# A change to a kernel

A Trainium2 kernel in raw Bass. Each change is traced through the code before it is run; then its result is given, and at the end why.

## The inputs

The reference program's inputs, by name, type and shape:

~~~text
L0_attn_a_x: float32 [8, 512, 256]
L0_attn_a_Wq: float32 [256, 1024]
L0_attn_a_Wk: float32 [256, 2048]
L0_attn_a_Wv: float32 [256, 2048]
L0_attn_a_Wb: float32 [256, 16]
L0_attn_a_Wa: float32 [256, 8]
L0_attn_a_A_log: float32 [8]
L0_attn_a_dt_bias: float32 [8]
L0_attn_a_conv_q_w: float32 [1024, 1, 4]
L0_attn_a_conv_k_w: float32 [2048, 1, 4]
L0_attn_a_conv_v_w: float32 [2048, 1, 4]
L0_attn_a_Wg: float32 [256, 1024]
L0_attn_a_norm_w: float32 [128]
L0_attn_a_Wo: float32 [1024, 256]
L0_attn_b_Wq: float32 [256, 2048]
L0_attn_b_Wk: float32 [256, 512]
L0_attn_b_Wv: float32 [256, 512]
L0_attn_b_Wg: float32 [2048, 4]
L0_attn_b_Wd: float32 [512, 4]
L0_attn_b_Wo: float32 [2048, 256]
L0_ffn_W1: float32 [512, 256]
L0_ffn_b1: float32 [512]
L0_ffn_W2: float32 [512, 512]
L0_ffn_b2: float32 [512]
L0_ffn_W3: float32 [256, 512]
L0_ffn_b3: float32 [256]
~~~

## The kernel

This version passes the check below. Parts that the changes do not touch are left out, as marked.

~~~python
from contextlib import ExitStack
import numpy as np
import concourse.bass as bass
from concourse import mybir
ACT = mybir.ActivationFunctionType
ALU = mybir.AluOpType
F32 = mybir.dt.float32
F32R = mybir.dt.float32r
AX_X = mybir.AxisListType.X
P = 128
B, L, D = 8, 512, 256
KD = D // P
TT = L // P
H = 8
NJ = 2
C = 64
NC = L // C
CONV = 4
NAB = H * NJ + H
# ... lines 20 to 23 left out
HKV, G = 4, 4
UNREACHED = 1.0e28
LEVELS = (4, 5, 6)
SM = 1 << LEVELS[0]
NSM = NC * P // SM
CONSTS = {}
_at = 0
for _name, _width in (("ident", P), ("ones", P), ("le_rep", P), ("gt_rep", P), ("pick0", P), ("pick1", P),
# ... lines 32 to 37 left out
def constants():
# ... lines 39 to 43 left out
    put("ident", np.eye(P))
# ... lines 45 to 69 left out
class Chain:
    def __init__(self, eng, sem):
        self.eng, self.sem, self.n, self.base = eng, sem, 0, 0
    def link(self, ins):
        self.n += 1
        ins.then_inc(self.sem, 1)
        self.eng.wait_ge(self.sem, self.base + self.n)
    def mark(self, ins):
        self.n += 1
        ins.then_inc(self.sem, 1)
        return self.n
    def turn(self, base, n=0):
        self.base, self.n = base, n
def build_tables(nc, io, sems):
    BH = B * H
    with ExitStack() as ctx:
        def sb(name, shape, dtype=F32):
            return ctx.enter_context(nc.sbuf_tensor(name, shape, dtype))
        def ps(name, shape):
            return ctx.enter_context(nc.psum_tensor(name, shape, F32))
        const = sb("t_const", [P, NCONST])
        cc = {k: const[:, lo:hi] for k, (lo, hi) in CONSTS.items()}
        w_ab = sb("t_w_ab", [P, KD, NAB])
        heads = sb("t_heads", [C, 2 * H])
        x = [sb(f"t_x{i}", [P, TT, D]) for i in (0, 1)]
        xn = sb("t_xn", [P, TT, D])
        stats = sb("t_stats", [P, TT, 6])
        mv = sb("t_mv", [P, TT, 2])
        rstd = sb("t_rstd", [P, TT])
        eps = sb("t_eps", [P, 1])
        xT = [sb(f"t_xT{i}", [P, KD, L]) for i in (0, 1)]
# ... lines 101 to 105 left out
        a_rec = sb("t_a_rec", [C, BH, NC])
        z = sb("t_z", [C, BH, NC])
        z2 = sb("t_z2", [C, BH, NC])
        poly = sb("t_poly", [C, BH, NC])
        g = sb("t_g", [C, BH, NC])
        tab = sb("t_tab", [P, BH, 5, NC])
        x_hi, x_lo = ([sb(f"t_x_{n}{i}", [P, KD, L], F32R) for i in (0, 1)] for n in ("hi", "lo"))
        g_hi = sb("t_g_hi", [C, BH, NC], F32R)
        g_lo = sb("t_g_lo", [C, BH, NC])
        ab = sb("t_ab", [C, B, NC * NAB])
        start = sb("t_start", [P, 8])
        NQ = HKV * G
# ... lines 118 to 126 stand in the diff
        def columns(first):
            return ab[:].rearrange("p b (c n) -> p b n c", n=NAB)[:, :, first:first + H, :]
        block = ctx.enter_context(nc.Block())
        @block.sync
        def _(sp):
            sp.dma_start(x[0][:], io["x"][0].rearrange("(m p) d -> p m d", p=P)).then_inc(s["t_x0"], 16)
            sp.dma_start(const[:], io["consts"]).then_inc(s["t_const"], 16)
            sp.dma_start(w_ab[:], io["w_ab"].rearrange("(k p) n -> p k n", p=P)).then_inc(s["t_const"], 16)
            sp.dma_start(heads[:], io["head_ab"].partition_broadcast(C)).then_inc(s["t_const"], 16)
            def load_x(b, par):
                sp.dma_start(x[par][:], io["x"][bass.ds(b, 1)].rearrange("a (m p) d -> p (a m) d", p=P)).then_inc(s[f"t_x{par}"], 16)
            def store_rows(b, par):
                for i, piece in enumerate((x_hi, x_lo)):
# ... lines 140 to 146 stand in the diff
                store_rows(b, par)
            load_x(1, 1)
            with sp.Fori(0, B // 2 - 1) as pair:
                for par in (0, 1):
                    turn(pair * 2 + par, par, True)
            for to, name in ((wq, "wqT"), (wv, "wvT"), (wg, "wg"), (wd, "wd")):
                sp.dma_start(to[:], io[name].rearrange("(p n) d -> p n d", p=P)).then_inc(s["t_gw"], 16)
            for par in (0, 1):
                turn(B - 2 + par, par, False)
            store_rows(B, 1)
# ... lines 157 to 163 left out
            sp.dma_start(io["tab_d"][:, 0:BH, :], flat).then_inc(s["t_out0"], 16)
            sp.dma_start(io["tab_d"][:, BH:BH + 1, :], flat[:, 0:1, :]).then_inc(s["t_out0"], 16)
            sp.wait_ge(s["t_out0"], 32 * (B // 2) + 48 + 1)
            sp.wait_ge(s["t_out1"], 32 * (B // 2) + 32 + 1)
        @block.gpsimd
        def _(pool):
            nc.gpsimd.memset(eps[:], LN_EPS).then_inc(s["t_init"], 1)
            nc.gpsimd.memset(tab[:], 0.0).then_inc(s["t_init"], 1)
            for i, name in enumerate(("t_out0", "t_out1", "t_tr", "t_sig", "t_xlo")):
                nc.gpsimd.memset(start[:, i:i + 1], 0.0).then_inc(s[name], 1)
# ... lines 174 to 195 stand in the diff
                for first, w, v, many in ((0, wq, wg, NQ), (HKV, wv, wd, HKV)):
                    at = k * 2 * HKV + first
                    for n in range(many):
                        mm = nc.tensor.matmul(ps_ab[:, at:at + HKV], w[:, n, k * P:(k + 1) * P], v[:, n, :], start=(n == 0), stop=(n == many - 1))
            mm.then_inc(s["t_gm"], 1)
            pe.wait_ge(s["t_g"], 1)
            gf = g[:].rearrange("p h c -> p (h c)")
            n = BH * NC
            nc.tensor.matmul(ps_tab[:, 0, 0:n], cc["le_rep"][0:C], gf, start=True, stop=True)
            nc.tensor.matmul(ps_tab[:, 1, 0:n], cc["gt_rep"][0:C], gf, start=True, stop=True)
            nc.tensor.matmul(ps_tab[:, 2, 0:n], cc["ones"][0:C], gf, start=True, stop=True)
            nc.tensor.matmul(ps_tab[:, 3, 0:n], cc["pick0"][0:C], beta[:, 0].rearrange("p h c -> p (h c)"), start=True, stop=False)
            nc.tensor.matmul(ps_tab[:, 3, 0:n], cc["pick1"][0:C], beta[:, 1].rearrange("p h c -> p (h c)"),
                             start=False, stop=True).then_inc(s["t_sum"], 1)
        @block.scalar
        def _(act):
# ... lines 212 to 228 stand in the diff
            act.wait_ge(s["t_abs"], 1)
            nc.scalar.activation(a_exp[:], a_abs[:], ACT.Exp, scale=-1.0).then_inc(s["t_exp"], 1)
            act.wait_ge(s["t_gm"], 1)
            nc.scalar.activation(gd[:].rearrange("p k n -> p (k n)"), ps_ab[:, 0:KD * 2 * HKV], ACT.Copy).then_inc(s["t_gd"], 1)
            act.wait_ge(s["t_sum"], 1)
            v = [ps_tab[:, i, 0:BH * NC].rearrange("p (h c) -> p h c", c=NC) for i in range(4)]
            nc.scalar.activation(tab[:, :, 1, :], v[0], ACT.Exp).then_inc(s["t_dec"], 1)
            nc.scalar.activation(tab[:, :, 3, :], v[1], ACT.Exp).then_inc(s["t_dec"], 1)
            nc.scalar.activation(tab[:, :, 2, :], v[2], ACT.Exp).then_inc(s["t_dec"], 1)
            nc.scalar.activation(tab[:, :, 0, :], v[3], ACT.Copy).then_inc(s["t_dec"], 1)
# ... lines 239 to 270 stand in the diff
            ch.link(V.tensor_scalar(beta[:], beta[:], 2.0, None, ALU.mult))
            ch.link(V.tensor_tensor(by_batch(a_in[:]), columns(NJ * H), per_head(heads[:, 0:H]), ALU.add))
            V.scalar_tensor_tensor(out=a_abs[:], in0=a_in[:], scalar=-1.0, in1=a_in[:], op0=ALU.mult, op1=ALU.max).then_inc(s["t_abs"], 1)
            dve.wait_ge(s["t_exp"], 1)
            ch.link(V.tensor_scalar(a_den[:], a_exp[:], 2.0, None, ALU.add))
            ch.link(V.reciprocal(a_rec[:], a_den[:]))
            ch.link(V.tensor_tensor(z[:], a_exp[:], a_rec[:], ALU.mult))
            ch.link(V.tensor_tensor(z2[:], z[:], z[:], ALU.mult))
            ch.link(V.tensor_scalar(poly[:], z2[:], 2.0 / 17, 2.0 / 15, ALU.mult, ALU.add))
            for n in (13, 11, 9, 7, 5, 3, 1):
                ch.link(V.tensor_tensor(poly[:], poly[:], z2[:], ALU.mult))
                ch.link(V.tensor_scalar(poly[:], poly[:], 2.0 / n, None, ALU.add))
            ch.link(V.tensor_tensor(poly[:], poly[:], z[:], ALU.mult))
            ch.link(V.scalar_tensor_tensor(out=poly[:], in0=a_in[:], scalar=0.0, in1=poly[:], op0=ALU.max, op1=ALU.add))
            ch.link(V.tensor_scalar(poly[:], poly[:], -1.0, None, ALU.mult))
# ... lines 286 to 288 left out
            ch.link(V.tensor_copy(g_hi[:], g[:]))
            V.tensor_tensor(g_lo[:], g[:], g_hi[:], ALU.subtract).then_inc(s["t_glo"], 1)
            ch.link(V.tensor_copy(tab[0:C, :, 4, :], g_hi[:]))
            V.scalar_tensor_tensor(out=tab[:, :, 1, :], in0=tab[:, :, 1, :], scalar=-1.0, in1=tab[:, :, 0, :],
                                   op0=ALU.mult, op1=ALU.mult).then_inc(s["t_tab"], 1)
T_SEMS = ["t_const", "t_x0", "t_x1", "t_xT", "t_out0", "t_out1", "t_tab", "t_init", "t_xn", "t_tr", "t_ab", "t_g", "t_sum", "t_A",
          "t_mv", "t_std", "t_sig", "t_beta", "t_abs", "t_exp", "t_dec", "t_dve", "t_xlo", "t_xhi", "t_glo", "t_move", "t_gw", "t_gm", "t_gd"]
K0, K1, V0, V1, QB, GB = range(6)
NB = 6
def delta_rule(nc, io, sems):
    with ExitStack() as ctx:
        def sb(name, shape, dtype=F32):
            return ctx.enter_context(nc.sbuf_tensor(name, shape, dtype))
        def ps(name, shape):
            return ctx.enter_context(nc.psum_tensor(name, shape, F32))
        def some(n, name, shape, dtype=F32):
            return [sb(f"{name}{i}", shape, dtype) for i in range(n)]
        HC = NC // 2
        QN = 4
        const = sb("g_const", [P, NCONST])
        cc = {k: const[:, lo:hi] for k, (lo, hi) in CONSTS.items()}
        levels = cc["levels"].rearrange("p (l n) -> p l n", l=len(LEVELS))
        norm_w = sb("g_norm_w", [P, 1])
        x_hi, x_lo = (sb(f"g_x_{i}", [P, KD, L], F32R) for i in ("hi", "lo"))
# ... lines 313 to 340 left out
        S = some(2, "g_S", [P, P])
# ... lines 342 to 345 left out
        on = sb("g_on", [P, TT, P])
# ... lines 347 to 352 left out
        lev = [ps(f"g_lev{i}", [P, HC, P]) for i in (0, 1)]
        r = [ps(f"g_r{i}", [P, L]) for i in range(4)]
        chn = ps("g_chn", [P, TT, P])
        ob = ps("g_ob", [P, TT, P])
# ... lines 357 to 374 left out
        def own_half(m):
            ap = m[:, :, 0:C]
            return bass.AP(tensor=ap.tensor, offset=ap.offset, ap=[list(ap.ap[0]), [2 * P, NC // 2], [P + C, 2], [1, C]])
        pairs = lambda t: t.rearrange("p (i e) n -> p i e n", e=2)
        def chunks_of(name):
            ap = io[name]
            return bass.AP(tensor=ap.tensor, offset=ap.offset, ap=[[P, P], [P * P + P, NC], [1, P]])
        def blocks_of(name):
            ap = io[name]
            return bass.AP(tensor=ap.tensor, offset=ap.offset, ap=[[SM * P + SM, NSM], [P, SM], [1, SM]])
# ... lines 385 to 398 left out
        def _(sp):
            sp.dma_start(const[:], io["consts"]).then_inc(s["d_const"], 16)
            sp.dma_start(norm_w[:], io["norm_w"]).then_inc(s["d_const"], 16)
            def store(u):
                sp.wait_ge(s["d_oT"], u + 1)
                sp.dma_start(io["oT_d"][bass.ds(u, 1)].rearrange("a p l -> p (a l)"), oT[:]).then_inc(s["d_store"], 16)
            def rows(b):
                for i, piece in enumerate((x_hi, x_lo)):
                    sp.dma_start(piece[:].rearrange("p k l -> p (k l)").bitcast(F32),
                                 io["xs_d"][bass.ds(b, 1), i:i + 1].rearrange("a i p n -> p (a i n)")).then_inc(s["d_x"], 16)
            def tables(u, par):
                sp.dma_start(tab[par][:].rearrange("p k c -> p (k c)"), io["tab_d"][:, bass.ds(u, 1), :].rearrange("p a k -> p (a k)")).then_inc(s[f"d_tab{par}"], 16)
# ... lines 411 to 414 left out
            def turn(u, q, pair, b, hp):
                par = q % 2
                store(u)
                sp.wait_ge(s["d_bv"], 2 * u + 2)
                tables(u + 1, 1 - par)
                sp.wait_ge(s["d_conv"], 5 * u + 1)
                tap_rows(hp * QN + q + 1, 1 - par)
                sp.wait_ge(s["d_L"], 2 * u + 4)
                sp.dma_start(chunks_of("lower_d"), Lm[par][:]).then_inc(s["d_Ls"], 16)
                sp.wait_ge(s["d_Ls"], 16 * u + 16)
                sp.dma_start(small[:], blocks_of("lower_d")).then_inc(s["d_D"], 16)
                if hp * QN + q == H - 1:
                    sp.wait_ge(s["d_proj"], NB * u + NB + 1)
                    rows(b + 1)
                sp.wait_ge(s["d_X"], u + 1)
                for i, name in enumerate(("low_d", "upp_d")):
                    sp.dma_start(blocks_of(name), inv[:, i]).then_inc(s["d_XT"], 16)
                sp.wait_ge(s["d_wlo"], u + 2)
                weights(hp * QN + q + 2)
                sp.wait_ge(s["d_un"], NL2 * u + NL2)
                sp.wait_ge(s["d_XT"], 32 * u + 32)
                sp.dma_start(T[:], chunks_of("low_d")).then_inc(s["d_TU"], 16)
                sp.wait_ge(s["d_u"], NC * u + NC)
                sp.dma_start(U[par][:], chunks_of("upp_d")).then_inc(s["d_TU"], 16)
# ... lines 439 to 445 left out
            for name in ("low_d", "upp_d"):
                ap = io[name]
                zeros = bv[0][:].rearrange("p c n -> p (c n)")
                sp.dma_start(bass.AP(tensor=ap.tensor, offset=ap.offset, ap=[[NC * P, P], [1, NC * P]]), zeros).then_inc(s["d_blank"], 16)
                sp.dma_start(bass.AP(tensor=ap.tensor, offset=ap.offset + NC * P * P, ap=[[NC, P], [1, NC]]), zeros[:, 0:NC]).then_inc(s["d_blank"], 16)
# ... lines 451 to 460 left out
        def _(pe):
            M = nc.tensor
            ident = cc["ident"]
# ... lines 464 to 709 left out
        def _(act):
            A = nc.scalar.activation
# ... lines 712 to 717 left out
            def first_tap(u, par, n):
                act.wait_ge(s["d_silu"], 5 * u + TURN[n] + 1)
                act.wait_ge(s["d_proj"], NB * u + 1 + TURN[n] + 1)
                A(conv[TURN[n] % 2][:], BANK[n][:], ACT.Copy, scale=taps[par][:, n, CONV - 1:CONV]).then_inc(s["d_tap"], 1)
            def copy_u(u, c):
                act.wait_ge(s["d_u"], NC * u + c + 1)
                A(us[:], chn[:, 1, :], ACT.Copy).then_inc(s["d_us"], 1)
            def copy_T(u, li, hf):
                act.wait_ge(s["d_T"], NT2 * u + 2 * li + hf + 1)
                if li == NLV - 2:
                    A(half(T, hf)[0:C, :, 0:C], lev[hf][0:C, :, 0:C], ACT.Copy).then_inc(s["d_Tc"], 1)
                else:
                    A(blk(half(T, hf), LEVELS[li], 0), blk(lev[hf][:], LEVELS[li], 0), ACT.Copy).then_inc(s["d_Tc"], 1)
# ... lines 731 to 739 left out
            def squares(u, hf):
                act.wait_ge(s["d_ktr"], 2 * u + 1 + hf)
                for c in range(hf * HC, (hf + 1) * HC):
                    ins = A(sq[:, c, :], by_chunk(ktr_b[hf])[:, c - hf * HC, :], ACT.Square, accum_out=ss[:, c:c + 1])
                ins.then_inc(s["d_ksq"], 1)
            def turn(u, q, pair=None, b=None, hp=None, own=True, inverse=True):
# ... lines 746 to 783 left out
                if own:
                    act.wait_ge(s["d_rk2"], u + 1)
                    A(rk[:], rk2[:], ACT.Sqrt).then_inc(s["d_rk"], 1)
# ... lines 787 to 792 left out
                A(osd[:], oden[:], ACT.Sqrt).then_inc(s["d_osd"], 1)
                if own:
                    act.wait_ge(s["d_qtr"], u + 1)
                    for m in range(TT):
                        ins = A(sqq[:, m, :], by_chunk(qtr_b)[:, m, :], ACT.Square, accum_out=ssq[:, m:m + 1])
                    ins.then_inc(s["d_qsq"], 1)
                    act.wait_ge(s[f"d_w{1 - par}"], 16 * (pair + par) + 16)
# ... lines 800 to 802 left out
            A(w_hi[0][:], w_raw[:], ACT.Copy).then_inc(s["d_whi"], 1)
# ... lines 804 to 813 left out
        def _(dve):
            V = nc.vector
            ch = Chain(dve, s["d_dve"])
            PER, PRE = 14, 1
            LAST = 2
            def convolve(u, par, n, first, last):
                y, x = conv[TURN[n] % 2], BANK[n]
                for k in range(first, last):
# ... lines 822 to 826 left out
                    ins = V.scalar_tensor_tensor(out=y[:, k:L], in0=x[:, 0:L - k], scalar=tap, in1=y[:, k:L], op0=ALU.mult, op1=ALU.add)
                    if k < CONV - 1:
                        conv_link[0] = ch.mark(ins)
                    else:
                        ins.then_inc(s["d_conv"], 1)
# ... lines 832 to 842 left out
            def lev_add(u, o, li, hf):
# ... lines 844 to 846 left out
                if li < NLV - 1:
                    for r in BLOCKS[l]:
                        to = half(U[o], hf)[r, :, r.start + (1 << l):r.stop]
                        ins = V.tensor_tensor(to, to, lev[hf][r, :, 0:1 << l], ALU.add)
                    ins.then_inc(s["d_U"], 1)
# ... lines 852 to 858 left out
            def chain_S(u, q, c):
                dve.wait_ge(s["d_ds"], (NC - 1) * u + c + 1)
                if c == 0:
                    ins = V.tensor_copy(S[1][:], chn[:, 2, :])
                else:
                    ins = V.scalar_tensor_tensor(out=S[(c + 1) % 2][:], in0=S[c % 2][:], scalar=ctab[(q + 2) % QN][:, 1, c:c + 1], in1=chn[:, 2, :],
                                                 op0=ALU.mult, op1=ALU.add)
                ins.then_inc(s["d_S"], 1)
            def lower(u, par, hf):
# ... lines 868 to 870 left out
                V.tensor_tensor(half(Lm[par], hf).rearrange("p c (t j) -> p c t j", j=NJ), gram_b[hf][:].rearrange("p c (t j) -> p c t j", j=NJ),
                                half(dm, hf).unsqueeze(3).to_broadcast([P, HC, C, NJ]), ALU.mult).then_inc(s["d_L"], 1)
# ... lines 873 to 875 left out
            def turn(u, q, pair=None, b=None, hp=None, own=True, inverse=True, base=None):
# ... lines 877 to 898 left out
                if own:
# ... lines 900 to 902 left out
                    V.reciprocal(rk2[:], ss[:]).then_inc(s["d_rk2"], 1)
                chain_R(u, q, 3)
                if own:
                    convolve(u, par, QB, 3, 4)
                    dve.wait_ge(s[f"d_tab{par}"], 16 * pair + 16)
# ... lines 908 to 956 left out
                V.tensor_tensor(on[:], ob[:], orec[:].unsqueeze(2).to_broadcast([P, TT, P]), ALU.mult).then_inc(s["d_on"], 1)
# ... lines 958 to 960 left out
                if own:
                    dve.wait_ge(s[f"d_w{1 - par}"], 16 * (pair + par) + 16)
# ... lines 963 to 988 left out
        def _(pool):
            G = nc.gpsimd
            ch = Chain(pool, s["d_sub"])
            STEPS = 2 * (SM - 2) + 2
            def sums(u, pair, par):
                pool.wait_ge(s[f"d_tab{par}"], 16 * pair + 16)
                g = tab[par][:, 4, :].unsqueeze(2).to_broadcast([P, NC, C])
                G.tensor_tensor(gsum[:, 0], g, cc["le"].unsqueeze(1).to_broadcast([P, NC, C]), ALU.mult)
                G.tensor_tensor(gsum[:, 1], g, cc["gt"].unsqueeze(1).to_broadcast([P, NC, C]), ALU.mult).then_inc(s["d_gm"], 1)
            def split_w(u, par):
# ... lines 999 to 1004 left out
                G.tensor_tensor(lo, raw, hi, ALU.subtract).then_inc(s["d_wlo"], 1)
            def substitute(u):
                pool.wait_ge(s["d_D"], 16 * u + 16)
                for k in range(1, SM - 1):
                    shape = [NSM, SM - 1 - k, k]
                    rest = small[:, k + 1:SM, 0:k]
# ... lines 1011 to 1017 left out
            def turn(u, q, pair, b, hp):
                par = q % 2
                ch.turn(u * STEPS)
                bc = lambda a: a.unsqueeze(2).to_broadcast([P, NC, C])
                pool.wait_ge(s["d_exp"], 3 * u + 2)
                G.tensor_tensor(dmt[par][:], dmt[par][:], cc["reach"].unsqueeze(1).to_broadcast([P, NC, C]), ALU.mult).then_inc(s["d_dp"], 1)
                pool.wait_ge(s["d_exp"], 3 * u + 3)
                sums(u + 1, pair + par, 1 - par)
                pool.wait_ge(s["d_rk2"], u + 1)
                ch.link(G.tensor_tensor(bk2[:], tab[par][:, 0, :], rk2[:], ALU.mult))
                G.tensor_tensor(dm[:], dm[:], bc(bk2[:]), ALU.mult).then_inc(s["d_dp"], 1)
                G.tensor_tensor(ctab[q][:, 0, :], tab[par][:, 1, :], rk2[:], ALU.mult)
                G.tensor_tensor(ctab[q][:, 1, :], tab[par][:, 2, :], cc["ones"][:, 0:NC], ALU.mult)
                split_w(u + 1, 1 - par)
                substitute(u)
                pool.wait_ge(s["d_silu"], 5 * u + 6)
                pool.wait_ge(s["d_o"], u + 3)
                span = lambda t: t[:].rearrange("p (i e n) -> p i e n", e=2, n=C)
                G.tensor_tensor(own_half(qg[par]), span(qT), span(gam[par]), ALU.mult).then_inc(s["d_qg"], 1)
                assert ch.n == STEPS
# ... lines 1038 to 1042 left out
            G.tensor_tensor(w_lo[0][:], w_raw[:], w_hi[0][:], ALU.subtract).then_inc(s["d_wlo"], 1)
# ... lines 1044 to 1058 left out
def feed_forward(nc, io, sems, p, src, dst, delta_out):
    with ExitStack() as ctx:
        def sb(name, shape, dtype=F32):
            return ctx.enter_context(nc.sbuf_tensor(f"{p}_{name}", shape, dtype))
        def ps(name, shape):
            return ctx.enter_context(nc.psum_tensor(f"{p}_{name}", shape, F32))
# ... lines 1065 to 1067 left out
        ident = sb("ident", [P, P])
# ... lines 1069 to 1079 left out
        xn = sb("xn", [P, TT, D])
        stats, mv, rstd, eps = sb("stats", [P, TT, 6]), sb("mv", [P, TT, 2]), sb("rstd", [P, TT]), sb("eps", [P, 1])
        mark, start = sb("mark", [P, 1]), sb("start", [P, 1])
        x_hi, x_lo = parts("xT", [P, KD, L])
# ... lines 1084 to 1104 left out
        def _(sp):
            def load(b, par):
                sp.dma_start(x[par][:], rows(io[src][bass.ds(b, 1)])).then_inc(s[f"x{par}"], 16)
            def load_heads(b):
                sp.dma_start(oT[:], io["oT_d"][bass.ds(b * H + 3, H)].rearrange("h p l -> p h l")).then_inc(s["oT"], 16)
            def store(b, par):
                sp.wait_ge(s["y"], 2 * b + 3)
                sp.dma_start(rows(io[dst][bass.ds(b, 1)]), xb[par][:]).then_inc(s[f"out{par}"], 16)
# ... lines 1113 to 1120 left out
            sp.dma_start(ident[:], io["consts"][:, CONSTS["ident"][0]:CONSTS["ident"][1]]).then_inc(s["id"], 16)
            sp.dma_start(raw_1[:].rearrange("p (k n) -> p k n", k=KD), rows_of("w1T")).then_inc(s["w1_in"], 16)
            sp.dma_start(b1[:], io["b1"]).then_inc(s["bias"], 16)
            sp.dma_start(b2[:], io["b2"]).then_inc(s["bias"], 16)
            sp.dma_start(b3[:], io["b3"].partition_broadcast(P)).then_inc(s["bias"], 16)
# ... lines 1126 to 1133 left out
            def turn(b, par, first, more):
                if more == 2:
                    sp.wait_ge(s["xb"], b + 1)
                    sp.wait_ge(s["xn"], b + 1)
                    load(b + 2, par)
                    if delta_out:
                        sp.wait_ge(s["o_lo"], H * b + 2 * H)
                        load_heads(b + 2)
                if not first:
                    store(b - 1, 1 - par)
# ... lines 1144 to 1148 left out
        def _(pe):
# ... lines 1150 to 1166 left out
            def turn_rows(b):
                pe.wait_ge(s["xn"], b + 1)
                for k in range(KD):
                    for m in range(TT):
                        mm = M.transpose(xps[k][:, m * P:(m + 1) * P], xn[:, m, k * P:(k + 1) * P], ident[:])
                    mm.then_inc(s["tr"], 1)
            def layer_one(b, first):
                pe.wait_ge(s["x_hi"], KD * b + KD)
                pe.wait_ge(s["x_lo"], KD * b + KD)
                for n in range(N1):
# ... lines 1177 to 1179 left out
                    product(hid[n][:], [(w1[0][:, k, at], w1[1][:, k, at], x_hi[:, k, :], x_lo[:, k, :]) for k in range(KD)]).then_inc(s["l1"], 1)
# ... lines 1181 to 1192 left out
            def turn(b, par, first, more):
                if first:
                    pe.wait_ge(s["w_lo"], READY["w1_in"])
                layer_one(b, first)
                if first:
                    pe.wait_ge(s["w_lo"], READY["w3_in"])
                else:
                    layer_three(b - 1)
                if more and delta_out:
                    project_out(b + 1, first)
                pe.wait_ge(s["h1_lo"], N1 * b + N1)
                for n in range(N2):
                    if more and n == N2 - 1:
                        turn_rows(b + 1)
                    layer_two(n)
# ... lines 1208 to 1215 left out
        def _(act):
            A = nc.scalar.activation
            def norm(b):
                act.wait_ge(s["mv"], b + 1)
                A(rstd[:], mv[:, :, 1], ACT.Sqrt, bias=eps[:]).then_inc(s["std"], 1)
            def columns(b):
                for k in range(KD):
                    act.wait_ge(s["tr"], KD * b + k + 1)
                    A(x_hi[:, k, :], xps[k][:], ACT.Copy).then_inc(s["x_hi"], 1)
            def heads(b, hs_):
                for h in hs_:
                    A(o_hi[:, h, :], oT[:, h, :], ACT.Copy).then_inc(s["o_hi"], 1)
            def relu(b, n, bias, done, free, first, sem):
                act.wait_ge(s[done], 4 * b + n + 1)
                if not first:
                    act.wait_ge(s[free[0]], 4 * b + free[1] + n + 1)
                A(hs[:, n, :], hid[n][:], ACT.Relu, bias=bias[:, n:n + 1]).then_inc(s[sem], 1)
            def high(b, n, hi, have, sem):
                act.wait_ge(s[have], 4 * b + n + 1)
                A(hi[:, n, :], hs[:, n, :], ACT.Copy).then_inc(s[sem], 1)
# ... lines 1236 to 1238 left out
            def turn(b, par, first, more):
                for n in range(N1):
                    relu(b, n, b1, "l1", ("h2_lo", -4), first, "h1")
                    high(b, n, h1_hi, "h1", "h1_hi")
                split = delta_out and more == 2
                if split:
                    act.wait_ge(s["oT"], 16 * b + 48)
                    act.wait_ge(s["wo"], 2 * b + 4)
                    heads(b + 2, (0, 1))
                if more:
                    norm(b + 1)
                second(b, 0)
                if split:
                    heads(b + 2, (2, 3))
                second(b, 1)
                if split:
                    heads(b + 2, (4, 5))
                second(b, 2)
                if split:
                    heads(b + 2, (6, 7))
                if more:
                    columns(b + 1)
                second(b, 3)
            act.wait_ge(s["eps"], 1)
            def split(i):
                pair, raw, name = weights[i]
                act.wait_ge(s[name], 16)
                A(flat(pair[0]), raw[:, 0:pair[0].shape[1] * pair[0].shape[2]], ACT.Copy).then_inc(s["w_hi"], 1)
# ... lines 1267 to 1278 left out
            act.wait_ge(s["bias"], 48)
# ... lines 1280 to 1286 left out
        def _(dve):
            V = nc.vector
            ch = Chain(dve, s["dve"])
            ADD = 2 if delta_out else 0
            PER = TT + 1 + TT + ADD
            def norm(b, par):
# ... lines 1293 to 1302 left out
                for m in range(TT):
                    ins = V.bn_aggr(mv[:, m, :], stats[:, m, :])
                ins.then_inc(s["mv"], 1)
# ... lines 1306 to 1309 left out
                V.memset(mark[:], 0.0).then_inc(s["xn"], 1)
                assert ch.n == PER
            def columns(b):
                for k in range(KD):
                    dve.wait_ge(s["x_hi"], KD * b + k + 1)
                    V.tensor_tensor(x_lo[:, k, :], xps[k][:], x_hi[:, k, :], ALU.subtract).then_inc(s["x_lo"], 1)
            def low(b, n, hi, lo, have, sem):
                dve.wait_ge(s[have], 4 * b + n + 1)
                V.tensor_tensor(lo[:, n, :], hs[:, n, :], hi[:, n, :], ALU.subtract).then_inc(s[sem], 1)
            def heads(b, hs_):
                for h in hs_:
                    dve.wait_ge(s["o_hi"], H * b + h + 1)
                    V.tensor_tensor(o_lo[:, h, :], oT[:, h, :], o_hi[:, h, :], ALU.subtract).then_inc(s["o_lo"], 1)
# ... lines 1323 to 1328 left out
            def turn(b, par, first, more):
                second = lambda n: low(b, n, h2_hi, h2_lo, "h2_hi", "h2_lo")
                split = delta_out and more == 2
                for n in range(N1):
                    low(b, n, h1_hi, h1_lo, "h1_hi", "h1_lo")
                if not first:
                    result(b - 1, 1 - par)
                if more:
                    norm(b + 1, 1 - par)
                if split:
                    heads(b + 2, (0, 1, 2, 3))
                second(0)
                if split:
                    heads(b + 2, (4, 5))
                second(1)
                if split:
                    heads(b + 2, (6, 7))
                second(2)
                if more:
                    columns(b + 1)
                second(3)
            def split(i):
                pair, raw, _ = weights[i]
                dve.wait_ge(s["w_hi"], i + 1)
                V.tensor_tensor(flat(pair[1]), raw[:, 0:pair[0].shape[1] * pair[0].shape[2]], flat(pair[0]), ALU.subtract).then_inc(s["w_lo"], 1)
            dve.wait_ge(s["eps"], 1)
# ... lines 1355 to 1370 left out
        def _(pool):
            G = nc.gpsimd
            G.memset(eps[:], LN_EPS).then_inc(s["eps"], 1)
            G.memset(start[:], 0.0).then_inc(s["y"], 1)
            def keep(b, par, first):
# ... lines 1376 to 1378 left out
                G.tensor_tensor(xb[par][:], x[par][:], b3[:].unsqueeze(1).to_broadcast([P, TT, D]), ALU.add).then_inc(s["xb"], 1)
            def turn(b, par, first, more):
                if more:
                    keep(b + 1, 1 - par, first)
            pool.wait_ge(s["bias"], 48)
# ... lines 1384 to 1388 left out
def attention(nc, io, sems, src, dst):
    with ExitStack() as ctx:
        def sb(name, shape, dtype=F32):
            return ctx.enter_context(nc.sbuf_tensor(f"a_{name}", shape, dtype))
        def ps(name, shape):
            return ctx.enter_context(nc.psum_tensor(f"a_{name}", shape, F32))
# ... lines 1395 to 1398 left out
        cc = {k: const[:, lo:hi] for k, (lo, hi) in CONSTS.items()}
        ident = cc["ident"]
# ... lines 1401 to 1411 left out
        xl, x, xn = sb("xl", [P, TT, D]), two("x", [P, TT, D]), sb("xn", [P, TT, D])
        stats, mv, rstd, eps = sb("stats", [P, TT, 6]), sb("mv", [P, TT, 2]), sb("rstd", [P, TT]), sb("eps", [P, 1])
        mark, spare, start = sb("mark", [P, TT]), sb("spare", [P, 1]), sb("start", [P, 1])
        x_hi, x_lo = two("x_hi", [P, KD, L], F32R), two("x_lo", [P, KD, L], F32R)
# ... lines 1416 to 1418 left out
        bias = two("bias", [P, TT, L])
# ... lines 1420 to 1447 left out
        def _(sp):
            rows = lambda ap: ap.rearrange("a (m p) d -> p (a m) d", p=P)
            def load_norm(b):
                sp.dma_start(xl[:], rows(io[src][bass.ds(b, 1)])).then_inc(s["xl"], 16)
            def load_x(b, bp):
                sp.dma_start(x[bp][:], rows(io[src][bass.ds(b, 1)])).then_inc(s[f"x{bp}"], 16)
# ... lines 1454 to 1457 left out
            def spread(b, bp):
                ap = io["keep_d"]
                sp.dma_start(bass.AP(tensor=ap.tensor, offset=ap.offset, ap=[[1, P], [P, HKV * TT]]), keep[:].rearrange("p n m -> p (n m)"), allow_slow_non_contiguous=True).then_inc(s["kept"], 16)
                sp.wait_ge(s["kept"], 16 * b + 16)
                sp.dma_start(kb[bp][:].rearrange("p n l -> p (n l)"), ap.partition_broadcast(P)).then_inc(s[f"kb{bp}"], 16)
            def store(b, bp):
                sp.wait_ge(s["xadd"], 2 * HKV * b + 2 * HKV)
                sp.dma_start(rows(io[dst][bass.ds(b, 1)]), x[bp][:]).then_inc(s[f"out{bp}"], 16)
# ... lines 1466 to 1477 left out
            def turn(b, bp, n, t, begin, more):
                if more or n < 2:
                    sp.wait_ge(s["w_lo"], t + 2)
                    load_w((n + 2) % HKV)
                if not (isinstance(t, int) and t < 2):
                    sp.wait_ge(s["y"], 2 * t - 2)
                load_wo(n, n % 2)
                head = isinstance(b, int) and b == 0
                if n == 0 and more:
                    sp.wait_ge(s["xn"], b + 1)
                    load_norm(b + 1)
                if n == 1:
                    if not head:
                        store(b - 1, 1 - bp)
                if n == 2 and more:
                    if not head:
                        sp.wait_ge(s[f"out{1 - bp}"], 8 * b + 8 * bp)
                        load_x(b + 1, 1 - bp)
                    sp.wait_ge(s["keep"], b + 2)
                    if not head:
                        sp.wait_ge(s["bp"], HKV * b)
                        sp.wait_ge(s["bd"], HKV * b)
                    else:
                        sp.wait_ge(s["wv_lo"], 1)
                    spread(b + 1, 1 - bp)
# ... lines 1503 to 1508 left out
        def _(pe):
# ... lines 1510 to 1521 left out
            def gate_rows(bp):
                for m in range(TT):
                    at = slice(m * P, (m + 1) * P)
                    mm = product(gates[:, m, :], [(x_hi[bp][:, k, at], x_lo[bp][:, k, at], gd_hi[:, k, :], gd_lo[:, k, :]) for k in range(KD)])
                mm.then_inc(s["gt"], 1)
            def value_rows(bp, m):
                at = slice(m * P, (m + 1) * P)
                product(pb[:], [(x_hi[bp][:, k, at], x_lo[bp][:, k, at], wv_hi[:, k, :], wv_lo[:, k, :]) for k in range(KD)]).then_inc(s["vp"], 1)
# ... lines 1530 to 1587 left out
            def turn(b, bp, n, t, begin, more):
# ... lines 1589 to 1605 left out
                elif n == 2:
                    pe.wait_ge(s["x_lo"], KD * b + 2 * KD)
# ... lines 1608 to 1703 left out
        def _(act):
            A = nc.scalar.activation
# ... lines 1706 to 1736 left out
            def turn(b, bp, n, t, begin, more):
                here, there = n % 2, 1 - n % 2
                nxt = more or n < HKV - 1
                exps(t, 1, (0, 1))
                query(t, 2)
                exps(t, 1, (2, 3))
                evac(t, 0)
                if nxt:
                    key(t + 1, there)
                if n == 1 and more:
                    columns(b + 1, 1 - bp, 0, pb)
                elif n == 3 and more:
                    value_rows(b + 1, 1 - bp, 2)
                if n == 2 and more:
                    gate(b + 1)
                exps(t, 2, (0, 1))
                query(t, 3)
                exps(t, 2, (2, 3))
                evac(t, 1)
                if n == 0 and more:
                    norm(b + 1)
                exps(t, 3, (0, 1))
                if nxt:
                    query(t + 1, 0)
                exps(t, 3, (2, 3))
                evac(t, 2)
                if more or n < 2:
                    split_w(t + 2, here)
                if n >= 2 and more:
                    value_rows(b + 1, 1 - bp, 0 if n == 2 else 3)
                if nxt:
                    exps(t + 1, 0, (0, 1))
                    query(t + 1, 1)
                    exps(t + 1, 0, (2, 3))
                evac(t, 3)
                if n == 1 and more:
                    columns(b + 1, 1 - bp, 1, pb)
                if n == 2 and more:
                    value_rows(b + 1, 1 - bp, 1)
# ... lines 1776 to 1792 left out
        def _(dve):
# ... lines 1794 to 1796 left out
            PER, PRO = 3 * G, 7
            def stats_of(b):
                pch.turn(b * PRO)
                dve.wait_ge(s["xl"], 16 * b + 16)
                for m in range(TT):
                    ins = V.bn_stats(stats[:, m, :], xl[:, m, :])
                pch.link(ins)
                V.memset(spare[:], 0.0)
                for m in range(TT):
                    ins = V.bn_aggr(mv[:, m, :], stats[:, m, :])
                ins.then_inc(s["mv"], 1)
            def scale_rows(b):
# ... lines 1809 to 1811 left out
                for m in range(TT):
                    ins = V.tensor_scalar(xn[:, m, :], xl[:, m, :], mv[:, m, 0:1], rstd[:, m:m + 1], ALU.subtract, ALU.mult)
# ... lines 1814 to 1816 left out
                V.tensor_tensor(x_lo[bp][:, k, :], bank[:], x_hi[bp][:, k, :], ALU.subtract).then_inc(s["x_lo"], 1)
# ... lines 1818 to 1875 left out
            def normalise(t, g):
# ... lines 1877 to 1881 left out
                for i in range(TT):
                    ins = V.tensor_scalar(pr[g % 2][:, i, 0:width(i)], pr[g % 2][:, i, 0:width(i)], rec[:, i:i + 1], None, ALU.mult)
# ... lines 1884 to 1979 left out
        def _(pool):
# ... lines 1981 to 1988 left out
            def spread(tp_, n, bp, count):
                pool.wait_ge(s[f"kb{bp}"], count)
                for i in range(1, TT):
                    ins = Gp.tensor_tensor(bias[tp_][:, i:i + 1, 0:i * P], kb[bp][:, n:n + 1, 0:i * P], zero.to_broadcast([P, 1, i * P]), ALU.add)
# ... lines 1993 to 1997 left out
                Gp.tensor_tensor(dg[:], cc["ident"].unsqueeze(1).to_broadcast([P, TAIL, P]), fl[:].unsqueeze(2).to_broadcast([P, TAIL, P]),
                                 ALU.mult).then_inc(s["dg"], 1)
            def turn(b, bp, n, t, begin, more):
                nxt = more or n < HKV - 1
                nb = 1 - bp if n == HKV - 1 else bp
                diagonals(t)
                if nxt:
                    if not begin:
                        pool.wait_ge(s["lg"], G * TT * t)
                    spread(1 - n % 2, (n + 1) % HKV, nb, 8 * b - 8 * bp + 16 if n < HKV - 1 else 8 * b + 8 * bp + 16)
# ... lines 2008 to 2079 left out
~~~

## The check

Each version is built for the chip and then run in the instruction-level simulator with its race detector on. The run must end, and the outputs must be finite and agree with the reference within bounds. A version can fail by a data race, a semaphore race, a deadlock, NaN or inf, wrong values, a read of memory that it has not written, or a refusal by the build. The simulator fills memory that was never written with NaN and refuses most reads of bytes that still belong to an earlier tile.

## Change 1, to the kernel above

~~~diff
--- before.py
+++ after.py
@@ -118,9 +118,9 @@
         wq, wv = sb("t_wq", [P, NQ, D]), sb("t_wv", [P, HKV, D])
         wg, wd = sb("t_wg", [P, NQ, HKV]), sb("t_wd", [P, HKV, HKV])
         gd = sb("t_gd", [P, KD, 2 * HKV])
-        ps_x = ps("t_ps_x", [P, 2, L])
         ps_ab = ps("t_ps_ab", [P, 512])
         ps_tab = ps("t_ps_tab", [P, 4, 512])
+        ps_x = [ps("t_ps_x", [P, 2, L]), ps_tab[:, 0:2, :]]
         by_batch = lambda t: t.rearrange("p (b h) c -> p b h c", b=B)
         per_head = lambda t: t.unsqueeze(1).unsqueeze(3).to_broadcast([C, B, H, NC])
         s = sems
@@ -140,7 +140,7 @@
                     sp.dma_start(io["xs_d"][bass.ds(b, 1), i:i + 1].rearrange("a i p n -> p (a i n)"),
                                  piece[par][:].rearrange("p k l -> p (k l)").bitcast(F32)).then_inc(s[f"t_out{par}"], 16)
             def turn(b, par, more):
-                sp.wait_ge(s["t_xT"], b + 1)
+                sp.wait_ge(s["t_xn"], b + 1)
                 if more:
                     load_x(b + 2, par)
                 sp.wait_ge(s["t_xlo"], b + 2)
@@ -174,22 +174,31 @@
         @block.tensor
         def _(pe):
             pe.wait_ge(s["t_const"], 48)
-            with pe.Fori(0, B // 2) as pair:
+            def turn_rows(b, par, free=True):
+                pe.wait_ge(s["t_xn"], b + 1)
+                if free:
+                    pe.wait_ge(s["t_xlo"], b)
+                for k in range(KD):
+                    for m in range(TT):
+                        mm = nc.tensor.transpose(ps_x[par][:, k, m * P:(m + 1) * P], xn[:, m, k * P:(k + 1) * P], cc["ident"])
+                mm.then_inc(s["t_tr"], 1)
+            def gate_rows(b, par):
+                pe.wait_ge(s["t_xT"], b + 1)
+                pe.wait_ge(s["t_sig"], b + 1)
+                for c in range(NC):
+                    for k in range(KD):
+                        mm = nc.tensor.matmul(ps_ab[0:C, c * NAB:(c + 1) * NAB], xT[par][:, k, c * C:(c + 1) * C],
+                                              w_ab[:, k, :], start=(k == 0), stop=(k == KD - 1))
+                mm.then_inc(s["t_ab"], 1)
+            turn_rows(0, 0, False)
+            with pe.Fori(0, B // 2 - 1) as pair:
                 for par in (0, 1):
                     b = pair * 2 + par
-                    pe.wait_ge(s["t_xn"], b + 1)
-                    pe.wait_ge(s["t_xlo"], b + 1)
-                    for k in range(KD):
-                        for m in range(TT):
-                            mm = nc.tensor.transpose(ps_x[:, k, m * P:(m + 1) * P], xn[:, m, k * P:(k + 1) * P], cc["ident"])
-                    mm.then_inc(s["t_tr"], 1)
-                    pe.wait_ge(s["t_xT"], b + 1)
-                    pe.wait_ge(s["t_sig"], b + 1)
-                    for c in range(NC):
-                        for k in range(KD):
-                            mm = nc.tensor.matmul(ps_ab[0:C, c * NAB:(c + 1) * NAB], xT[par][:, k, c * C:(c + 1) * C],
-                                                  w_ab[:, k, :], start=(k == 0), stop=(k == KD - 1))
-                    mm.then_inc(s["t_ab"], 1)
+                    turn_rows(b + 1, 1 - par)
+                    gate_rows(b, par)
+            turn_rows(B - 1, 1)
+            gate_rows(B - 2, 0)
+            gate_rows(B - 1, 1)
             pe.wait_ge(s["t_sig"], B + 1)
             pe.wait_ge(s["t_gw"], 64)
             for k in range(KD):
@@ -212,17 +221,29 @@
             act.wait_ge(s["t_init"], 2)
             act.wait_ge(s["t_const"], 48)
             nc.scalar.activation(heads[:, H:2 * H], heads[:, H:2 * H], ACT.Exp).then_inc(s["t_A"], 1)
-            with act.Fori(0, B // 2) as pair:
+            def root(b):
+                act.wait_ge(s["t_mv"], b + 1)
+                nc.scalar.activation(rstd[:], mv[:, :, 1], ACT.Sqrt, bias=eps[:]).then_inc(s["t_std"], 1)
+            def rows_out(b, par, pair):
+                act.wait_ge(s["t_tr"], b + 2)
+                nc.scalar.activation(xT[par][:], ps_x[par][:], ACT.Copy).then_inc(s["t_xT"], 1)
+                act.wait_ge(s[f"t_out{par}"], 32 * pair + 1)
+                nc.scalar.activation(x_hi[par][:], ps_x[par][:], ACT.Copy).then_inc(s["t_xhi"], 1)
+            def gates_out(b):
+                act.wait_ge(s["t_ab"], b + 1)
+                nc.scalar.activation(ab[:, bass.ds(b, 1), :], ps_ab[0:C, 0:NC * NAB].unsqueeze(1), ACT.Copy).then_inc(s["t_sig"], 1)
+            root(0)
+            root(1)
+            rows_out(0, 0, 0)
+            with act.Fori(0, B // 2 - 1) as pair:
                 for par in (0, 1):
                     b = pair * 2 + par
-                    act.wait_ge(s["t_mv"], b + 1)
-                    nc.scalar.activation(rstd[:], mv[:, :, 1], ACT.Sqrt, bias=eps[:]).then_inc(s["t_std"], 1)
-                    act.wait_ge(s["t_tr"], b + 2)
-                    nc.scalar.activation(xT[par][:], ps_x[:], ACT.Copy).then_inc(s["t_xT"], 1)
-                    act.wait_ge(s[f"t_out{par}"], 32 * pair + 1)
-                    nc.scalar.activation(x_hi[par][:], ps_x[:], ACT.Copy).then_inc(s["t_xhi"], 1)
-                    act.wait_ge(s["t_ab"], b + 1)
-                    nc.scalar.activation(ab[:, bass.ds(b, 1), :], ps_ab[0:C, 0:NC * NAB].unsqueeze(1), ACT.Copy).then_inc(s["t_sig"], 1)
+                    root(b + 2)
+                    rows_out(b + 1, 1 - par, pair + par)
+                    gates_out(b)
+            rows_out(B - 1, 1, B // 2 - 1)
+            gates_out(B - 2)
+            gates_out(B - 1)
             act.wait_ge(s["t_sig"], B + 1)
             for j in range(NJ):
                 nc.scalar.activation(by_batch(beta[:, j]), columns(j * H), ACT.Sigmoid).then_inc(s["t_beta"], 1)
@@ -239,32 +260,43 @@
         @block.vector
         def _(dve):
             ch = Chain(dve, s["t_dve"])
-            PER = 2 * TT
+            PER = 2
             V = nc.vector
             dve.wait_ge(s["t_init"], 2)
             dve.wait_ge(s["t_A"], 1)
-            with dve.Fori(0, B // 2) as pair:
+            def moments(b, par, pair):
+                dve.wait_ge(s[f"t_x{par}"], 16 * pair + 16)
+                for m in range(TT - 1):
+                    V.bn_stats(stats[:, m, :], x[par][:, m, :])
+                ch.link(V.bn_stats(stats[:, TT - 1, :], x[par][:, TT - 1, :]))
+                V.memset(a_rec[:, 0, 0:1], 0.0)
+                for m in range(TT - 1):
+                    V.bn_aggr(mv[:, m, :], stats[:, m, :])
+                V.bn_aggr(mv[:, TT - 1, :], stats[:, TT - 1, :]).then_inc(s["t_mv"], 1)
+            def normed(b, par):
+                dve.wait_ge(s["t_std"], b + 1)
+                dve.wait_ge(s["t_tr"], b + 1)
+                ch.link(V.reciprocal(rstd[:], rstd[:]))
+                for m in range(TT):
+                    ins = V.tensor_scalar(xn[:, m, :], x[par][:, m, :], mv[:, m, 0:1], rstd[:, m:m + 1], ALU.subtract, ALU.mult)
+                ins.then_inc(s["t_xn"], 1)
+            def rest(b, par):
+                dve.wait_ge(s["t_xhi"], b + 1)
+                V.tensor_tensor(x_lo[par][:], ps_x[par][:], x_hi[par][:], ALU.subtract).then_inc(s["t_xlo"], 1)
+            moments(0, 0, 0)
+            normed(0, 0)
+            moments(1, 1, 0)
+            normed(1, 1)
+            with dve.Fori(0, B // 2 - 1) as pair:
                 for par in (0, 1):
                     b = pair * 2 + par
-                    ch.turn(b * PER)
-                    dve.wait_ge(s[f"t_x{par}"], 16 * pair + 16)
-                    for m in range(TT):
-                        ch.link(V.bn_stats(stats[:, m, :], x[par][:, m, :]))
-                    V.memset(a_rec[:, 0, 0:1], 0.0)
-                    for m in range(TT - 1):
-                        V.bn_aggr(mv[:, m, :], stats[:, m, :])
-                    V.bn_aggr(mv[:, TT - 1, :], stats[:, TT - 1, :]).then_inc(s["t_mv"], 1)
-                    dve.wait_ge(s["t_std"], b + 1)
-                    dve.wait_ge(s["t_tr"], b + 1)
-                    ch.link(V.reciprocal(rstd[:], rstd[:]))
-                    for m in range(TT):
-                        ins = V.tensor_scalar(xn[:, m, :], x[par][:, m, :], mv[:, m, 0:1], rstd[:, m:m + 1], ALU.subtract, ALU.mult)
-                        if m < TT - 1:
-                            ch.link(ins)
-                    ins.then_inc(s["t_xn"], 1)
+                    ch.turn((b + 2) * PER)
+                    moments(b + 2, par, pair + 1)
+                    rest(b, par)
+                    normed(b + 2, par)
                     assert PER == ch.n
-                    dve.wait_ge(s["t_xhi"], b + 1)
-                    V.tensor_tensor(x_lo[par][:], ps_x[:], x_hi[par][:], ALU.subtract).then_inc(s["t_xlo"], 1)
+            rest(B - 2, 0)
+            rest(B - 1, 1)
             ch.turn(B * PER)
             dve.wait_ge(s["t_beta"], NJ)
             dve.wait_ge(s["t_sig"], B + 1)
~~~

### Trace

1. Hunks in order.
   - H1: `ps_x` becomes a list of the old two-bank tensor and `ps_tab[:, 0:2, :]`.
   - H2: SP reloads x after `t_xn` instead of `t_xT`.
   - H3: PE is split into `turn_rows` and `gate_rows`, with row b+1 transposed before gate b. The `t_xlo` wait goes from b+1 to b and is absent for row 0.
   - H4: ACT is split into `root`, `rows_out`, `gates_out` with a prologue and an epilogue.
   - H5: DVE is split into `moments`, `normed`, `rest`. `PER` becomes 2, and several links go.

2. H1, space and shape. `ps_x` takes 2 banks, `ps_ab` 1 and `ps_tab` 4, so 7 of 8, unchanged. `ps_tab[:, 0:2, :]` is [128, 2, 512], the shape of `[P, 2, L]`. Each transpose writes 128 fp32 columns inside one bank. PE writes PSUM and ACT and DVE read it, which is legal.

3. H1, can the final `ps_tab[:, 0, 0:n]` matmul overwrite row 7 while it is being read? PE waits for `t_g`. DVE issues `rest(B - 1, 1)` before everything that leads to g, and `rest(7)` waits `t_xhi` >= 8, which follows both ACT reads. The Trainium skill states that VectorE and ScalarE are strict FIFO queues, so g's completion follows these reads. Closed by `pe.wait_ge(s["t_g"], 1)`.

4. H3, reuse of a `ps_x` half. `turn_rows(b)` overwrites row b-2. `t_xlo` starts from Pool's 1, and `rest(j)` brings it to j+2, so `t_xlo >= b` means `rest(b-2)` has ended. For b=2 it is >= 2, after `rest(0)`; for b=4, >= 4, after `rest(2)`; for b=7, >= 7, after `rest(5)`. ACT's reads precede `rest` through `t_xhi`. While row b+1 is written, row b is read in other banks, so there is no bank conflict.

5. H2. `moments(b)` and `normed(b)` are the only printed readers of x[par], and both end by `t_xn` = b+1. `load_x(b + 2, par)` after it is safe.

6. H5, data. `stats`: the link on the last `bn_stats` covers the earlier three by FIFO completion. `mv`: `moments(1)` follows `normed(0)`, which waited `t_std` >= 1, so `root(0)` has read it. RAW into `tensor_scalar` goes through ACT's `t_std`. `rstd`: `root(1)` waits `t_mv` >= 2, incremented after `normed(0)` on DVE, so it does not overwrite a value in use; the reciprocal is linked. `xn`: `normed(b)` waits `t_tr` >= b+1, which is Pool's 1 plus b transposed rows. All close.

7. Chain counts. The prologue makes 4 links with base 0. At b=0, `ch.turn((b + 2) * PER)` sets base 4, and the turn makes 2 links, waiting 5 and 6. At b=5 the base is 14, waiting 15 and 16. The tail base is 16. `assert PER == ch.n` holds with 2.

8. H4, buffers. `rows_out(b + 1, 1 - par, pair + par)`: b=0 gives row 1, `t_out1` >= 1; b=1 gives row 2, `t_out0` >= 33, the two stores of row 0 plus one; b=5 (pair 2) gives row 6, `t_out0` >= 97; row 7 waits `t_out1` >= 97. `x_hi` and `x_lo` are therefore free. `xT[1-par]` was read by gate b-1, and `gates_out(b-1)` waited `t_ab` >= b on ACT before it. `ps_ab` is held by `t_sig` >= b+1 on PE.

9. Deadlock. First trips: DVE `normed(0)`, PE row 0, ACT `rows_out(0)`, DVE `normed(1)` on `t_tr` >= 2. SP loads row 2 after `t_xn` >= 1, so `moments(2)` runs, then `rest(0)` on `t_xhi` >= 1. PE row 1 needs `t_xn` >= 2, which is met. `normed(2)` needs `t_tr` >= 3, from row 1. At b=3, `moments(5)` needs row 5, loaded by SP's turn 3 after `t_xlo` >= 4, which `rest(2)` gave in the previous trip. At the end `rest(6)` and `rest(7)` need only ACT's rows 6 and 7. No cycle.

10. Start marks with two incrementers. Pool does `nc.gpsimd.memset(start[:, i:i + 1], 0.0).then_inc(s[name], 1)` for `t_out0, t_out1, t_tr, t_sig, t_xlo`, the last being `t_xlo`. For each: does something wait for Pool's 1 before the other engine adds?
    - `t_tr`: `normed(0)` waits >= 1 before `t_xn`, which gates PE's first increment. Ordered.
    - `t_sig`: `gate_rows(0)` waits >= 1 before `t_ab`, which gates ACT. Ordered.
    - `t_out0`, `t_out1`: ACT waits >= 1 before `x_hi`, and the stores follow through `t_xhi` and `t_xlo`. Ordered.
    - `t_xlo`: before the change, PE waited `t_xlo` >= 1 at b=0 before transposing row 0, and `rest(0)` depended on that transpose. Now `turn_rows(0, 0, False)` skips the wait.

11. Is another path from Pool's `t_xlo` increment to `rest(0)` left? `rest(0)` waits `t_xhi` >= 1. That comes from ACT after `t_tr` >= 2 and `t_out0` >= 1; `t_tr` from PE row 0 after `t_xn` >= 1; `t_xn` from DVE after `t_std`, `t_tr` >= 1. `moments(2)` before it needs SP's load after `t_xn`. Pool's `t_init`, `t_out0` and `t_tr` increments all come earlier in Pool's order than `t_xlo`, so they do not prove that the last memset ended. SP's first `t_xlo` wait is >= 2, which needs `rest(0)` itself.

12. Who then meets PE's first `t_xlo` wait? `turn_rows(1, 1)` waits `t_xlo` >= 1. DVE's `rest(0)` depends on row 0 only: `normed(1)` waits `t_tr` >= 2, and nothing before `rest(0)` waits for row 1. So DVE may add 1 before PE passes this wait, and Pool's 1 is unordered with it. Either increment can satisfy >= 1. The values stay correct, since row 1 writes a fresh half and >= 2 still needs both increments, but the wait is ambiguous as the semaphore race is defined.

13. The remaining operands. `bass.ds(B - 2, 1)` with an integer resembles the integer `load_x(1, 1)`. Indexing `ps_x[1]`, already a view, is ordinary slicing. No unwritten read: every row is transposed before `rows_out` through `t_tr` >= b+2.

14. Weighing. Data order, banks, chain counts and progress close. The one opening is the `t_xlo` start mark: dropping row 0's wait removes the only order between Pool's increment and DVE's first, while row 1's `t_xlo` >= 1 still stands where either can meet it. The forecast is a semaphore race. The remaining doubt is whether the detector reports it when Pool's memset lands long before.

Verdict before the run: it fails with a semaphore race (chance of passing: 30 in 100).

### Result

The version failed with a semaphore race.

~~~text
SemaphoreRace: DVE (I-479) increments semaphore 122:t_xlo from 1 to 2 and is not ordered after PE (I-164)'s wait for it >= 1, which can be met by Pool (I-138) (incremented it to 1) and also by this update: on hardware the wait may pass after either.
~~~

## Trying a fix

Steps 10 to 12 found this: I-138 is Pool's start mark, I-479 is `rest(0)`'s increment of `t_xlo`, and I-164 is row 1's wait >= 1. The repair tried orders Pool's mark before `rest(0)`; a PE wait ahead of row 0 does so.

~~~diff
--- before.py
+++ after.py
@@ -191,4 +191,5 @@
                                               w_ab[:, k, :], start=(k == 0), stop=(k == KD - 1))
                 mm.then_inc(s["t_ab"], 1)
+            pe.wait_ge(s["t_xlo"], 1)
             turn_rows(0, 0, False)
             with pe.Fori(0, B // 2 - 1) as pair:
~~~

Row 0's `t_tr`, ACT's `t_xhi` and `rest(0)` now follow a wait that only Pool can meet. Row 1's wait >= 1 may still be passed late, but DVE's increment is then ordered after the one that it counts, which is safe. Pool's mark depends on no row, so no cycle arises, and no count or buffer changes. The remaining risk is a second fault that the first one hid, perhaps in the links dropped from DVE. Chance of passing: 88 in 100.

The patched version passed the check.

The run confirms that the added wait removes the report; the patched version was not run on a chip. It cures the fault: PE waits for Pool's mark before row 0, so `rest(0)` must follow it. It gives up only the start of row 0's transposes ahead of that mark; the overlap of rows stays. A DVE wait for `t_xlo` >= 1 before `rest(0)` would supply the same order.

## Why change 1 failed

An increment that a wait for at least a count did not count is safe when ordered after that wait or after the increments that it counted. Before the change, PE's `b + 1`, 1 for row 0, gave this order: it stood ahead of the transpose that `rest(0)` depended on.

On a chip the early pass at >= 1 would be harmless: row 1 goes to an unused half, and `t_xn` orders later rows. Only the checker objects; not run on a chip.

The trace in hindsight. The forecast was right, and steps 10 to 12 decided it. The result settles step 14's doubt whether the detector reports it.

Step 12's ">= 2 still needs both increments" is true, though the trace gives no reason for it. `rest(1)` comes after `moments(3, 1, 1)` on DVE, which needs row 3, and SP loads row 3 in its turn 1, after its turn 0 has waited for `t_xlo` >= 2. So `rest(0)` and `rest(1)` cannot make 2 without Pool's 1.

Step 4 closed reuse through `t_xlo` alone and missed a second order: `normed(b)` follows `rest(b-2)` on DVE, and PE waits for `t_xn` >= b+1. Its "`rest(j)` brings it to j+2" holds once Pool's mark has counted, which the patched version makes sure of before `rest(0)`.

To carry over. When a software pipeline drops the first wait on a semaphore that carries another engine's start mark, check that the main incrementer's first update is still ordered after the next wait, or else after the start mark that this wait counts; check also whether another semaphore already orders the reuse.
